# A change to a kernel

A Trainium2 kernel in raw Bass. Each change is traced through the code before it is run; then its result is given, and at the end why.

## The inputs

From the reference program:

~~~python
kernel_name = 'mk_prb_d1_jaxref_r4_5f0852'
~~~

The reference program's inputs, by name, type and shape:

~~~text
L0_attn_x: float32 [4, 512, 1024]
L0_attn_Wq: float32 [1024, 1024]
L0_attn_bq: float32 [1024]
L0_attn_Wk: float32 [1024, 1024]
L0_attn_bk: float32 [1024]
L0_attn_Wv: float32 [1024, 1024]
L0_attn_bv: float32 [1024]
L0_attn_Wo: float32 [1024, 1024]
L0_attn_bo: float32 [1024]
L0_ffn_gate_q: int32 [3584, 1024]
L0_ffn_gate_s: float32 [3584, 8]
L0_ffn_up_q: int32 [3584, 1024]
L0_ffn_up_s: float32 [3584, 8]
L0_ffn_down_q: int32 [1024, 3584]
L0_ffn_down_s: float32 [1024, 28]
~~~

## The kernel

This version passes the check below. Parts that the changes do not touch are left out, as marked.

~~~python
from contextlib import ExitStack
import numpy as np
import concourse.bass as bass
from concourse import mybir
F32 = mybir.dt.float32
F16 = mybir.dt.float16
I32 = mybir.dt.int32
ALU = mybir.AluOpType
ACT = mybir.ActivationFunctionType
AX_X = mybir.AxisListType.X
P = 128
HI, LO = 0, 1
BANK = 512
def build(nc, x_in, Wq, bq, Wk, bk, Wv, bv, Wo, bo, gate_q, gate_s, up_q, up_s, down_q, down_s, out):
    B, S, H = x_in.shape
    T = B * S
    KT = H // P
    DH = 32
    NH = H // DH
    TG = P // DH
    GROUPS = P // TG
    INTER = gate_q.shape[0]
    NI = INTER // P
    TT = T // P
    HALF = T // 2
    CHUNK = T // 4
    CT = CHUNK // P
    EPS = 1e-5
    THRESH = 0.001
    INV_SQRT_D = float(np.float32(1.0 / np.sqrt(DH)))
    W_SCALE = 64.0
    W_UNSCALE = 1.0 / W_SCALE
# ... lines 33 to 35 left out
    ctx_dram = nc.dram_tensor("ctx_scratch", [TT, P, 2, KT, P], F16).ap()
    xt_dram = nc.dram_tensor("xt_scratch", [TT, P, 2, KT, P], F16).ap()
    with ExitStack() as whole:
        def sem(name):
            return whole.enter_context(nc.semaphore(name))
        def sb(stack, name, shape, dt):
            return stack.enter_context(nc.sbuf_tensor(name, shape, dt))
        ident32 = sb(whole, "ident32", [P, P], F32)
        ident16 = sb(whole, "ident16", [P, P], F16)
        bias_o = sb(whole, "bias_o", [P, KT], F32)
        psum = whole.enter_context(nc.psum_tensor("banks", [P, 8, BANK], F32))
# ... lines 47 to 56 left out
                w_rows = sb(s1, "w_rows", [P, 4, H], F32)
            with ExitStack() as s2:
                turned = sb(s2, "turned", [P, 3, P * NH], F16)
                probs_t = sb(s2, "probs_t", [P, GROUPS * P], F16)
                stacks = sb(s2, "stacks", [P, 3, NH, 4 * DH], F16)
                s_c = sb(s2, "s_c", [P, GROUPS, DH], F32)
                p_c = sb(s2, "p_c", [P, GROUPS, DH], F32)
                p_stack = sb(s2, "p_stack", [P, GROUPS, 4, DH], F16)
                ctx_32 = sb(s2, "ctx_32", [P, KT, P], F32)
                ctx_parts = sb(s2, "ctx_parts", [P, 2, KT, P], F16)
        LOWER = 74 * 1024
# ... lines 68 to 97 left out
        w_turned = sem("w_turned")
        w_hi = sem("w_hi")
        w_lo = sem("w_lo")
# ... lines 101 to 108 left out
        xn_ready = sem("xn_ready")
        x_turned = sem("x_turned")
        x_hi = sem("x_hi")
        x_lo = sem("x_lo")
        xt_stored = sem("xt_stored")
        unit_done = sem("unit_done")
        unit_copied = sem("unit_copied")
        unit_hi = sem("unit_hi")
        unit_lo = sem("unit_lo")
        batch_done = sem("batch_done")
        batch_out = [sem("batch_out_act"), sem("batch_out_dve")]
        s_done = sem("s_done")
        s_out = sem("s_out")
        row_max = sem("row_max")
        shifted = sem("shifted")
        exp_done = sem("exp_done")
        mask_done = sem("mask_done")
        sum_done = sem("sum_done")
        recip_done = sem("recip_done")
        norm_done = sem("norm_done")
        p_hi = sem("p_hi")
        p_lo = sem("p_lo")
        pv_done = sem("pv_done")
# ... lines 132 to 159 left out
        tail_added = sem("tail_added")
        res_loaded = [sem(f"res_loaded{k}") for k in range(4)]
        y_stored = sem("y_stored")
        anchors = sem("anchors")
        def anchor(eng):
            eng.sem_inc(anchors, 1)
        block = whole.enter_context(nc.Block())
        GATE, UP, DOWN = 0, 1, 2
        Q, K, V = 0, 1, 2
        STEPS = [["T0"], ["T1"], ["T2"], ["T3"], ["T4"], ["T5"], ["T6", "T7"], ["S0"], ["S1"], ["S2"],
                 ["S3"], ["T8"], ["T9"], ["T10"], ["T11"], ["X"], [], [], [], ["T12"], ["T13", "V0"],
                 ["T14", "V1"], ["T15", "V2"], ["V3"]]
        QUARTERS = len(STEPS)
        STATS_AT, ROOT_AT, NORM_AT, SHIFT_AT, EXP_AT, MASK_AT, DIVIDE_AT, P_AT = 6, 8, 9, 10, 11, 12, 13, 15
        CONTEXT_AT = 2
        LAST_UNITS = (QUARTERS - 2) // 2
        def walk(eng, first, body):
            first()
            body(1)
            with eng.Fori(2, TT - 1) as i:
                body(i)
            body(TT - 1)
            body(TT)
        NEXT_NORM = 18
        def opening(weights, first_x, quarter, next_norm, next_x):
            for w in range(4):
                weights(w)
            first_x()
            for w in range(4, 3 * KT):
                weights(w)
                quarter(w - 4)
                if w == NEXT_NORM:
                    next_norm()
            next_x()
            for s in range(3 * KT - 4, 3 * KT):
                quarter(s)
        def steps_of(i, s):
            for name in STEPS[s]:
                kind, n = name[0], int(name[1:] or 0)
                if kind == "X":
                    if not isinstance(i, int) or i + 1 < TT:
                        yield kind, n
                else:
                    yield kind, n
        def wo_half(part, n2):
            n, k = n2 // 2, 4 * (n2 % 2)
            return wo_t[:, part, k:k + 4, n * P:(n + 1) * P]
        def wo_bank():
            return psum[:, 1, :].rearrange("p (k r) -> p k r", r=P)
        def output_bank(n):
            return n % 2 if n > KT else 0
        def projects(i):
            return not (isinstance(i, int) and i == TT)
        def wait_pos(eng, s, value):
            if not isinstance(value, int) or value > 0:
                eng.wait_ge(s, value)
        BATCH_BANK = 2
        def pair(n):
            return psum[:, 4 + 2 * n:6 + 2 * n, :].rearrange("p b c -> p (b c)")
        X_TURN = 4
        def turn_of(w):
            return w if w < X_TURN else w + 1
        def rows_landed(w):
            return 16 * (w // 4 + 1) + 48 * max(0, w // 4 + 1 - 2 * KT // 4)
        def weight_pair(w):
            n = (4, 6, 2)[turn_of(w) % 3]
            return psum[:, n:n + 2, :].rearrange("p b c -> p (b c)")
        def x_pair(i):
            return pair(1) if isinstance(i, int) and i < 2 else pair(0)
        def batch_bank(m):
            return psum[:, BATCH_BANK + m % 2, :].bitcast(F16)
        def s_pair(k):
            return k % 2
        def v_pair(k):
            return (k + 1) % 2
        def block_copies(j, k, rs, engine_copy, out_sem):
            src = pair(v_pair(k)).rearrange("p (g c) -> p g c", c=P)
            for r in rs:
                for h4 in range(TG):
                    s_ap = src[r * DH:(r + 1) * DH, :, r * DH:(r + 1) * DH]\
                        .rearrange("p g (a h) -> p h a g", h=TG)[:, h4, :, :]
                    d_ap = ctx_32[h4 * DH:(h4 + 1) * DH, :, :]\
                        .rearrange("p a (g r) -> p r a g", r=TG)[:, r, :, 8 * k:8 * k + 8]
                    last = engine_copy(d_ap, s_ap)
            last.then_inc(out_sem, 1)
        def unit_view(u):
            return unit32[:, u % 2, :].rearrange("p (h d) -> p h d", d=DH)
        def stack_view(u, part):
            mat, x0 = u // 2, (u % 2) * (NH // 2)
            places = ((0, 1) if part == HI else (2, 3)) if mat == 0 else ((0, 2) if part == HI else (1, 3))
            return [stacks[:, mat, x0:x0 + NH // 2, n * DH:(n + 1) * DH] for n in places]
        def batch_dest(eng, j, m):
            if m < 8:
                wait_pos(eng, s_done, j * 4)
            else:
                wait_pos(eng, pv_done, j * 4)
            if m >= 12:
                return probs_t[:, (m - 12) * 8 * P:(m - 11) * 8 * P]
            return turned[:, m // 4, :].rearrange("p (t x) -> p t x", x=NH)[:, :, 8 * (m % 4):8 * (m % 4) + 8]
        def batch_source(m):
            return batch_bank(m) if m >= 12 else batch_bank(m).rearrange("p (x t) -> p t x", t=P)
        FIRST_DOWN = 20
        EARLY = 16 - FIRST_DOWN // 2
        def downs(t, idx):
            if idx % 2:
                return
            if idx >= FIRST_DOWN and has_prev(t):
                yield 1, (idx - FIRST_DOWN) // 2
            if idx < FIRST_DOWN and not (isinstance(t, int) and t < 2):
                yield 2, EARLY + idx // 2
        def downs_before(t, idx):
            if idx > FIRST_DOWN:
                return 16 * (t - 1) + (idx - FIRST_DOWN + 1) // 2
            if isinstance(t, int) and t < 2:
                return 0
            return 16 * (t - 2) + (EARLY + (idx + 1) // 2)
        def adds_to(idx):
            return idx - 2 * (1 + idx // 16)
        def has_prev(t):
            return not (isinstance(t, int) and t == 0)
        def has_next(t):
            return not (isinstance(t, int) and t == NI - 1)
        OUT = -1
        LEAD = 11
        TAIL = [(NI - 2, d) for d in range(EARLY, 16)] + [(NI - 1, d) for d in range(LEAD)]
# ... lines 285 to 287 left out
        def by_pool(item):
            return item[1] % 3 == (1 if item[0] == OUT else 0)
        TAIL_FROM = 16 * (NI - 2) + EARLY
        TAIL_POOL = [item for item in TAIL if by_pool(item)]
        TAIL_FAST = [item for item in TAIL if not by_pool(item)]
        def made_by(items, half):
            return 1 + max(n for n, (t, d) in enumerate(items) if t == NI - 1 and d // 8 == half)
        TURN_UP, TURN_DOWN, TURN_GATE = 5, 11, 25
        AFTER_TURN = {(TURN_UP + 1) // 2 + EARLY, (TURN_DOWN + 1) // 2 + EARLY, (TURN_GATE + 1 - FIRST_DOWN) // 2}
        def halves_of(d):
            return (1, 0) if d in AFTER_TURN else (0, 1)
        CONV_DOWN, CONV_GATE, CONV_UP = 7, 21, 27
        LAST_USE = (30, 31, 29)
        def gu_pair(n):
            return psum[:, 2 * n:2 * n + 2, :].rearrange("p b c -> p (b c)")
        def turned_weights(mat, t):
            if mat == DOWN:
                return down_t[:, :, :, :].rearrange("p a k o -> p (a k o)")[:, bass.ds((t % 2) * KT * P, KT * P)]
            return gu_t[:, mat, :, :].rearrange("p k o -> p (k o)")
        h_flat = h_parts.rearrange("p a b c d -> p (a b c d)")
        def h_part(t, half, part):
            return h_flat[:, bass.ds((t % 2) * (4 * HALF) + (half * 2 + part) * HALF, HALF)]
        def tiles(eng, body):
            body(0)
            body(1)
            with eng.Fori(2, NI - 1) as t:
                body(t)
            body(NI - 1)
        @block.tensor
        def _(pe):
            mm, turn = nc.tensor.matmul, nc.tensor.transpose
            pe.wait_ge(const_ready, 2)
            def weights(w):
# ... lines 321 to 328 left out
                for k in range(KT):
                    last = turn(weight_pair(w)[:, k * P:(k + 1) * P], w_rows[:, w % 4, k * P:(k + 1) * P],
                                ident32[:])
                last.then_inc(w_turned, 1)
            def turn_x(i):
                pe.wait_ge(xn_ready, i + 1)
# ... lines 335 to 352 left out
                for k in ks:
                    for n, (wp, xp) in enumerate(((HI, HI), (LO, HI), (HI, LO))):
                        at = (i % 2) * (2 * KT * P) + (xp * KT + k) * P
                        last = mm(psum[:, u % 2, :], xt_tile[:, :, :].rearrange("p a b -> p (a b)")[:, bass.ds(at, P)],
                                  wt[:, u // 2, wp, k, (u % 2) * BANK:(u % 2 + 1) * BANK],
                                  start=(k == 0 and n == 0), stop=(k == KT - 1 and n == 2))
                if s % 4 == 3:
                    last.then_inc(unit_done, 1)
            def batch(j, m):
                if m < 12 and m % 4 == 0:
                    pe.wait_ge(unit_lo, j * 6 + (2 * (m // 4) + 2))
                if m >= 12:
                    pe.wait_ge(p_lo, j * 4 + (m - 12 + 1))
                wait_pos(pe, batch_out[m % 2], j * 8 + m // 2)
                for n in range(8):
                    x = 8 * (m % 4) + n
                    src = stacks[:, m // 4, x, :] if m < 12 else p_stack[:, x, :, :].rearrange("p a b -> p (a b)")
                    last = turn(batch_bank(m)[:, n * P:(n + 1) * P], src, ident16[:])
                last.then_inc(batch_done, 1)
            def scores(j, k):
                if k == 0:
                    pe.wait_ge(batch_out[0], j * 8 + 4)
                    pe.wait_ge(batch_out[1], j * 8 + 4)
                    wait_pos(pe, pv_out[0], j * 4)
                    wait_pos(pe, pv_out[1], j * 4)
                elif k >= 2:
                    pe.wait_ge(s_out, j * 4 + (k - 1))
                for n in range(8):
                    at = (8 * k + n) * P
                    last = mm(pair(s_pair(k))[:, n * P:(n + 1) * P], turned[:, Q, at:at + P],
                              turned[:, K, at:at + P], start=True, stop=True)
                last.then_inc(s_done, 1)
            def head_products(j, k):
                if k == 0:
                    pe.wait_ge(batch_out[0], j * 8 + 6)
                    pe.wait_ge(batch_out[1], j * 8 + 6)
                    pe.wait_ge(s_out, j * 4 + 4)
                elif k == 1:
                    if not isinstance(j, int):
                        pe.wait_ge(x_lo, j + 3)
                        pe.wait_ge(x_hi, j + 3)
                    else:
                        pe.wait_ge(x_lo, min(j + 3, TT))
                        pe.wait_ge(x_hi, min(j + 3, TT))
                else:
                    pe.wait_ge(pv_out[0], j * 4 + (k - 1))
                    pe.wait_ge(pv_out[1], j * 4 + (k - 1))
                pe.wait_ge(batch_out[k % 2], j * 8 + (6 + k // 2 + 1))
                for n in range(8):
                    at = (8 * k + n) * P
                    last = mm(pair(v_pair(k))[:, n * P:(n + 1) * P], turned[:, V, at:at + P],
                              probs_t[:, at:at + P], start=True, stop=True)
                last.then_inc(pv_done, 1)
            def first_quarter(s):
                pe.wait_ge(w_hi, 4 * (s // 4) + 4)
                pe.wait_ge(w_lo, 4 * (s // 4) + 4)
                project(0, s)
            def turn_wo(n2):
                n, half = n2 // 2, n2 % 2
                pe.wait_ge(wo_loaded[n % 2], 16 * (n // 2 + 1))
                if n2 == 0:
                    pe.wait_ge(unit_copied, TT * 6)
                else:
                    pe.wait_ge(wo_hi, n2)
                    pe.wait_ge(wo_lo, n2)
                for k in range(4):
                    last = turn(psum[:, 1, k * P:(k + 1) * P],
                                wo_rows[:, n % 2, (4 * half + k) * P:(4 * half + k + 1) * P], ident32[:])
                last.then_inc(wo_turned, 1)
            def output_unit(n, ks):
# ... lines 423 to 436 left out
                if ks[-1] == KT - 1:
                    last.then_inc(proj_done, 1)
            def tile_2(i):
                for s in range(QUARTERS):
                    if projects(i):
                        project(i, s)
                    else:
                        if s < 2 * KT:
                            turn_wo(s)
                        if s >= 2:
                            output_unit(s // 2 - 1, range(4 * (s % 2), 4 * (s % 2) + 4))
                    for kind, n in steps_of(i, s):
                        if kind == "X":
                            turn_x(i + 1)
                        elif kind == "T":
                            batch(i - 1, n)
                        elif kind == "S":
                            scores(i - 1, n)
                        else:
                            head_products(i - 1, n)
            walk(pe, lambda: opening(weights, lambda: turn_x(0), first_quarter, lambda: None,
                             lambda: turn_x(1)), tile_2)
            def turn_q(mat, t, downs_made):
                pe.wait_ge(q_conv[mat], t + 1)
                wait_pos(pe, down_copied, 2 * downs_made - 1)
                bank = psum[:, 6, :].bitcast(F16)
                for k in range(KT):
                    last = turn(bank[:, k * P:(k + 1) * P], q_16[:, mat, k * P:(k + 1) * P], ident16[:])
                last.then_inc(q_turned[mat], 1)
            for n in range(LAST_UNITS, 4 * KT):
                if n == 4 * KT - 1:
                    pe.wait_ge(pv_out[0], TT * 4)
                    pe.wait_ge(pv_out[1], TT * 4)
                    turn_q(GATE, 0, 0)
                    pe.wait_ge(q_ready[GATE], 1)
# ... lines 472 to 489 left out
            def down_operands(t, d):
                if d == 0:
                    pe.wait_ge(q_ready[DOWN], t + 1)
                if d % 8 == 0:
                    pe.wait_ge(h_lo, t * 2 + (d // 8 + 1))
            def down_half(bank, t, d, c):
                half, ho = d // 8, d % 8
                weights = down_t[:, :, :, :].rearrange("p a k o -> p (a k o)")
                for part in (HI, LO):
                    at = (t % 2) * (4 * HALF) + ((half * 2 + part) * HALF + c * BANK)
                    last = mm(psum[:, bank, :], weights[:, bass.ds((t % 2) * (KT * P) + ho * P, P)],
                              h_flat[:, bass.ds(at, BANK)], start=(part == HI), stop=(part == LO))
                return last
            def down(t, d, n, order, order_before, turned=None):
                down_operands(t, d)
                for c in order:
                    wait_pos(pe, down_copied, 2 * n + (order_before.index(c) - 1))
                    if c == 0 and turned:
                        pe.wait_ge(q_ready[turned[0]], turned[1])
                    down_half(6 + c, t, d, c).then_inc(down_done, 1)
            pe.wait_ge(proj_out, 4 * KT)
# ... lines 511 to 531 left out
            def turn_out(u, pair_at, done, halves):
                for k in range(KT):
                    last = turn(psum[:, pair_at + k // 4, (k % 4) * P:(k % 4 + 1) * P],
                                acc[:, u // 8, k, (u % 8) * P:(u % 8 + 1) * P], ident32[:])
                    if k == KT - 1 or (halves and k == KT // 2 - 1):
                        last.then_inc(done, 1)
# ... lines 538 to 562 left out
        def _(act):
            run = nc.scalar.activation
            def weights(w):
                act.wait_ge(w_turned, w + 1)
                run(wt[:, w // KT, HI, :, (w % KT) * P:(w % KT + 1) * P],
                    weight_pair(w).rearrange("p (k r) -> p k r", r=P), ACT.Copy,
                    scale=W_SCALE).then_inc(w_hi, 1)
            def root(i):
                act.wait_ge(ln_var, i + 1)
                run(ln_small[:, 3:4], ln_small[:, 2:3], ACT.Sqrt).then_inc(ln_std, 1)
            def x_part(i):
                act.wait_ge(x_turned, i + 1)
                wait_pos(act, xt_stored, i * 16 - 16)
                wait_pos(act, unit_done, i * 6 - 6)
                flat = xt_tile[:, :, :].rearrange("p a b -> p (a b)")
                run(flat[:, bass.ds((i % 2) * (2 * KT * P), KT * P)], x_pair(i), ACT.Copy).then_inc(x_hi, 1)
            def unit_part(i, u):
                act.wait_ge(unit_copied, i * 6 + (u + 1))
                if not isinstance(i, int) or i:
                    act.wait_ge(batch_done, i * 16 + (4 * (u // 2) - 12))
                dst, src = stack_view(u, HI), unit_view(u)
                for n in range(2):
                    last = run(dst[n], src, ACT.Copy)
                last.then_inc(unit_hi, 1)
            def batch_copy(j, m):
                act.wait_ge(batch_done, j * 16 + (m + 1))
                dst = batch_dest(act, j, m)
                run(dst, batch_source(m), ACT.Copy).then_inc(batch_out[0], 1)
            def scores_out(j, k):
                act.wait_ge(s_done, j * 4 + (k + 1))
                if k == 0:
                    wait_pos(act, mask_done, j)
                src = pair(s_pair(k)).rearrange("p (g c) -> p g c", c=P)
                for r in range(TG):
                    last = run(s_c[r * DH:(r + 1) * DH, 8 * k:8 * k + 8, :],
                               src[r * DH:(r + 1) * DH, :, r * DH:(r + 1) * DH], ACT.Copy, scale=INV_SQRT_D)
                last.then_inc(s_out, 1)
            def exponentials(j):
                act.wait_ge(shifted, j + 1)
                run(p_c[:], p_c[:], ACT.Exp).then_inc(exp_done, 1)
            def prob_hi(j, q):
                if q == 0:
                    act.wait_ge(norm_done, j + 1)
                wait_pos(act, batch_done, j * 16 + (q - 3))
                for n in range(2):
                    last = run(p_stack[:, 8 * q:8 * q + 8, n, :], p_c[:, 8 * q:8 * q + 8, :], ACT.Copy)
                last.then_inc(p_hi, 1)
            def context_hi(j):
                act.wait_ge(pv_out[0], j * 4 + 4)
                act.wait_ge(pv_out[1], j * 4 + 4)
                wait_pos(act, ctx_stored, j * 16)
                run(ctx_parts[:, HI, :, :], ctx_32[:], ACT.Copy).then_inc(ctx_hi, 1)
            def head_copies(j, k):
                act.wait_ge(pv_done, j * 4 + (k + 1))
                if k == 0:
                    wait_pos(act, ctx_lo, j)
                block_copies(j, k, (0, 1), lambda d, s: run(d, s, ACT.Copy), pv_out[0])
            def wo_part(n2):
                act.wait_ge(wo_turned, n2 + 1)
                if n2 == 0:
                    act.wait_ge(unit_done, 6 * TT)
                run(wo_half(HI, n2), wo_bank(), ACT.Copy, scale=W_SCALE).then_inc(wo_hi, 1)
            def output_out(n):
                c, ho = n // KT, n % KT
                act.wait_ge(proj_done, n + 1)
                run(acc[:, c // 2, ho, (c % 2) * CHUNK:(c % 2 + 1) * CHUNK], psum[:, output_bank(n), :], ACT.Identity,
                    bias=bias_o[:, ho:ho + 1], scale=W_UNSCALE).then_inc(proj_out, 1)
            def tile_2(i):
                for s in range(QUARTERS):
                    if s == CONTEXT_AT and not (isinstance(i, int) and i == 1):
                        context_hi(i - 2)
                    if not projects(i):
                        if s < 2 * KT:
                            wo_part(s)
                        if s > 2 and s % 2:
                            output_out(s // 2 - 1)
                    for kind, n in steps_of(i, s):
                        if kind == "X":
                            x_part(i + 1)
                        elif kind == "T" and n % 2 == 0:
                            batch_copy(i - 1, n)
                        elif kind == "S":
                            scores_out(i - 1, n)
                        elif kind == "V":
                            head_copies(i - 1, n)
                    if s == ROOT_AT and (not isinstance(i, int) or i + 1 < TT):
                        root(i + 1)
                    if s == EXP_AT:
                        exponentials(i - 1)
                    if s == P_AT:
                        for q in range(4):
                            prob_hi(i - 1, q)
                    if s % 4 == 3 and projects(i):
                        unit_part(i, s // 4)
                if not projects(i):
                    context_hi(i - 1)
            root(0)
            def first_quarter(s):
                if s % 4 == 0 and s:
                    unit_part(0, s // 4 - 1)
                if s == QUARTERS - 1:
                    unit_part(0, 5)
            walk(act, lambda: opening(weights, lambda: x_part(0), first_quarter, lambda: root(1),
                              lambda: x_part(1)), tile_2)
            def conv(mat, t):
                act.wait_ge(q_loaded[mat], t * 16 + 16)
                wait_pos(act, q_turned[mat], t)
                run(q_16[:, mat, :], q_raw[:, mat, :], ACT.Copy).then_inc(q_conv[mat], 1)
            def keep(mat, t):
                act.wait_ge(q_turned[mat], t + 1)
                if mat == GATE:
                    wait_pos(act, gu_done, t * 32 - 16)
                if mat == UP:
                    wait_pos(act, gu_done, t * 32)
                if mat == DOWN:
                    wait_pos(act, down_done, t * 32 - 32)
                run(turned_weights(mat, t), psum[:, 6, :].bitcast(F16), ACT.Copy)\
                    .then_inc(q_ready[mat], 1)
            act.wait_ge(xt_stored, 16 * TT)
            act.wait_ge(ctx_lo, TT)
            for n in range(LAST_UNITS, 4 * KT):
                if n == 4 * KT - 4:
# ... lines 685 to 691 left out
            def first_group(t, mat, half):
                acc_of, scale = (g_acc, gate_scale) if mat == GATE else (u_acc, up_scale)
                act.wait_ge(gu_done, t * 32 + (16 * mat + half + 1))
                if mat == UP:
                    wait_pos(act, h_done, t * 2 + (half - 1))
                else:
                    wait_pos(act, silu_done, t * 2 + (half - 1))
                anchor(act)
                run(acc_of[:, half, :], gu_pair((16 * mat + half) % 3), ACT.Copy,
                    scale=scale[:, :, :].rearrange("p t k -> p (t k)")[:, bass.ds(t * KT, 1)]).then_inc(gu_first, 1)
            def silu(t, half):
                act.wait_ge(gu_added, t * 28 + (12 + half + 1))
                wait_pos(act, h_lo, t * 2 + (half - 1))
                wait_pos(act, h_hi, t * 2 + (half - 1))
                run(h_sb[:, half, :], g_acc[:, half, :], ACT.Silu).then_inc(silu_done, 1)
            def hidden_hi(t, half):
                act.wait_ge(h_done, t * 2 + (half + 1))
                run(h_part(t, half, HI), h_sb[:, half, :], ACT.Copy).then_inc(h_hi, 1)
            def down_copy(t, d, n, order):
                scale = 1.0
                if not (isinstance(t, int) and t == OUT):
                    scale = down_scale[:, :, :].rearrange("p h t -> p (h t)")[:, bass.ds(t + (d % 8) * NI, 1)]
                act.wait_ge(down_added, n + 1)
                buffer = (n if isinstance(n, int) else d) % 2
                for m, c in enumerate(order):
                    act.wait_ge(down_done, 2 * n + (m + 1))
                    anchor(act)
                    run(down_tmp[:, buffer, c * BANK:(c + 1) * BANK], psum[:, 6 + c, :], ACT.Copy, scale=scale)\
                        .then_inc(down_copied, 1)
# ... lines 721 to 750 left out
        def _(dve):
            v = nc.vector
            def layer_stats(i):
                dve.wait_ge(x_loaded, i * 16 + 16)
                for c in range(2):
                    v.bn_stats(stats[:, c, :], x_tile[:, c * 512:(c + 1) * 512]).then_inc(ln_stats, 1)
                dve.wait_ge(ln_stats, i * 2 + 2)
                anchor(dve)
                v.bn_aggr(ln_small[:, 0:2], stats[:, :, :]).then_inc(ln_mv, 1)
                dve.wait_ge(ln_mv, i + 1)
                v.tensor_scalar(ln_small[:, 2:3], ln_small[:, 1:2], EPS, None, ALU.add).then_inc(ln_var, 1)
            def layer_norm(i):
                dve.wait_ge(ln_std, i + 1)
                v.reciprocal(ln_small[:, 4:5], ln_small[:, 3:4]).then_inc(ln_rstd, 1)
                dve.wait_ge(ln_rstd, i + 1)
                v.tensor_scalar(x_tile[:], x_tile[:], ln_small[:, 0:1], ln_small[:, 4:5],
                                ALU.subtract, ALU.mult).then_inc(xn_ready, 1)
            def x_part(i):
                flat = xt_tile[:, :, :].rearrange("p a b -> p (a b)")
                dve.wait_ge(x_hi, i + 1)
                v.tensor_tensor(flat[:, bass.ds((i % 2) * (2 * KT * P) + KT * P, KT * P)], x_pair(i),
                                flat[:, bass.ds((i % 2) * (2 * KT * P), KT * P)], ALU.subtract).then_inc(x_lo, 1)
            def weights(w):
                at = slice((w % KT) * P, (w % KT + 1) * P)
                dve.wait_ge(w_hi, w + 1)
                v.scalar_tensor_tensor(out=wt[:, w // KT, LO, :, at],
                                       in0=weight_pair(w).rearrange("p (k r) -> p k r", r=P), scalar=W_SCALE,
                                       in1=wt[:, w // KT, HI, :, at], op0=ALU.mult,
                                       op1=ALU.subtract).then_inc(w_lo, 1)
            def unit_copy(i, u):
                dve.wait_ge(unit_done, i * 6 + (u + 1))
                wait_pos(dve, unit_lo, i * 6 + (u - 1))
                v.scalar_tensor_tensor(out=unit32[:, u % 2, :], in0=psum[:, u % 2, :], scalar=W_UNSCALE,
                                       in1=bias_qkv[:, u // 2, (u % 2) * BANK:(u % 2 + 1) * BANK],
                                       op0=ALU.mult, op1=ALU.add).then_inc(unit_copied, 1)
            def batch_copy(j, m):
                dve.wait_ge(batch_done, j * 16 + (m + 1))
                dst = batch_dest(dve, j, m)
                v.tensor_copy(dst, batch_source(m)).then_inc(batch_out[1], 1)
            def over_heads(ap):
                return ap.rearrange("p (g a) -> p g a", a=1).broadcast_to((P, GROUPS, DH))
            def softmax_shift(j):
                dve.wait_ge(s_out, j * 4 + 4)
                v.tensor_reduce(sums[:, 0, :], s_c[:], AX_X, ALU.max).then_inc(row_max, 1)
                dve.wait_ge(row_max, j + 1)
                wait_pos(dve, p_lo, j * 4)
                v.tensor_tensor(p_c[:], s_c[:], over_heads(sums[:, 0, :]), ALU.subtract).then_inc(shifted, 1)
            def softmax_mask(j):
                dve.wait_ge(exp_done, j + 1)
                v.scalar_tensor_tensor(out=p_c[:], in0=s_c[:], scalar=THRESH, in1=p_c[:],
                                       op0=ALU.is_gt, op1=ALU.mult).then_inc(mask_done, 1)
                dve.wait_ge(mask_done, j + 1)
                v.tensor_reduce(sums[:, 1, :], p_c[:], AX_X, ALU.add).then_inc(sum_done, 1)
            def softmax_divide(j):
                dve.wait_ge(sum_done, j + 1)
                v.reciprocal(sums[:, 2, :], sums[:, 1, :]).then_inc(recip_done, 1)
                dve.wait_ge(recip_done, j + 1)
                v.tensor_tensor(p_c[:], p_c[:], over_heads(sums[:, 2, :]), ALU.mult).then_inc(norm_done, 1)
            def head_copies(j, k):
                dve.wait_ge(pv_done, j * 4 + (k + 1))
                if k == 0:
                    wait_pos(dve, ctx_lo, j)
                block_copies(j, k, (2, 3), lambda d, s: v.tensor_copy(d, s), pv_out[1])
            def wo_part(n2):
                dve.wait_ge(wo_hi, n2 + 1)
                v.scalar_tensor_tensor(out=wo_half(LO, n2), in0=wo_bank(), scalar=W_SCALE, in1=wo_half(HI, n2),
                                       op0=ALU.mult, op1=ALU.subtract).then_inc(wo_lo, 1)
            def tile_2(i):
                more = not isinstance(i, int) or i + 1 < TT
                for s in range(QUARTERS):
                    if s % 4 == 3 and projects(i):
                        unit_copy(i, s // 4)
                    if not projects(i) and s < 2 * KT:
                        wo_part(s)
                    for kind, n in steps_of(i, s):
                        if kind == "X":
                            x_part(i + 1)
                        elif kind == "T" and n % 2:
                            batch_copy(i - 1, n)
                        elif kind == "V":
                            head_copies(i - 1, n)
                    if s == STATS_AT and more:
                        layer_stats(i + 1)
                    if s == NORM_AT and more:
                        layer_norm(i + 1)
                    if s == SHIFT_AT:
                        softmax_shift(i - 1)
                    if s == MASK_AT:
                        softmax_mask(i - 1)
                    if s == DIVIDE_AT:
                        softmax_divide(i - 1)
            layer_stats(0)
            layer_norm(0)
            def first_quarter(s):
                if s == 4:
                    dve.wait_ge(bias_loaded, 4 * 16)
                    dve.wait_ge(bias_turned, 1)
                if s % 4 == 0 and s:
                    unit_copy(0, s // 4 - 1)
                if s == QUARTERS - 1:
                    unit_copy(0, 5)
            def next_norm():
                layer_stats(1)
                layer_norm(1)
# ... lines 855 to 870 left out
            def hidden(t, half):
                dve.wait_ge(silu_done, t * 2 + (half + 1))
                dve.wait_ge(gu_added, t * 28 + (26 + half + 1))
                v.tensor_tensor(h_sb[:, half, :], h_sb[:, half, :], u_acc[:, half, :], ALU.mult).then_inc(h_done, 1)
            def hidden_lo(t, half):
                dve.wait_ge(h_hi, t * 2 + (half + 1))
                v.tensor_tensor(h_part(t, half, LO), h_sb[:, half, :], h_part(t, half, HI), ALU.subtract)\
                    .then_inc(h_lo, 1)
            def tile(t):
                if has_prev(t):
                    hidden(t - 1, 0)
                    hidden(t - 1, 1)
                for idx in range(32):
                    if idx // 2 % 8:
                        add_group(t, idx)
                    if idx in (16, 17) and has_prev(t):
                        hidden_lo(t - 1, idx - 16)
# ... lines 888 to 906 left out
        def _(pool):
            g = nc.gpsimd
            g.memset(ident32[:], 0.0).then_inc(const_mem, 1)
            g.memset(ident16[:], 0.0).then_inc(const_mem, 1)
            pool.wait_ge(const_mem, 2)
            for m in (ident32, ident16):
# ... lines 913 to 915 left out
            g.tensor_copy(bias_qkv[:, 2, :].rearrange("p (d h) -> p d h", h=NH),
                          unit32[:, :, :].rearrange("p a n -> p (a n)").rearrange("p (h d) -> p d h", d=DH))\
                .then_inc(bias_turned, 1)
            def lo_part(dst, src, hi):
                return g.tensor_tensor(dst, src, hi, ALU.subtract)
            def unit_part(i, u):
                pool.wait_ge(unit_hi, i * 6 + (u + 1))
                src, hi = unit_view(u), stack_view(u, HI)
                for n in range(2):
                    last = lo_part(stack_view(u, LO)[n], src, hi[n])
                last.then_inc(unit_lo, 1)
            def prob_lo(j, q):
                pool.wait_ge(p_hi, j * 4 + (q + 1))
                at = slice(8 * q, 8 * q + 8)
                for n in range(2):
                    last = lo_part(p_stack[:, at, 2 + n, :], p_c[:, at, :], p_stack[:, at, n, :])
                last.then_inc(p_lo, 1)
            def context_lo(j):
                pool.wait_ge(ctx_hi, j + 1)
                lo_part(ctx_parts[:, LO, :, :], ctx_32[:], ctx_parts[:, HI, :, :]).then_inc(ctx_lo, 1)
            def tile_2(i):
                for s in range(QUARTERS):
                    if s == P_AT:
                        for q in range(4):
                            prob_lo(i - 1, q)
                    if s % 4 == 3 and projects(i):
                        unit_part(i, s // 4)
                context_lo(i - 1)
            def first_units():
                for u in range(6):
                    unit_part(0, u)
            walk(pool, first_units, tile_2)
            pool.sem_inc(down_added, 2)
            def add_down(at, half, ho):
                pool.wait_ge(down_copied, at * 2 + 2)
                pool.wait_ge(down_added, at + 1)
                buffer = (at if isinstance(at, int) else 8 * half + ho) % 2
                g.tensor_tensor(acc[:, half, ho, :], acc[:, half, ho, :], down_tmp[:, buffer, :],
                                ALU.add).then_inc(down_added, 1)
# ... lines 955 to 959 left out
            for n, (t, d) in enumerate(TAIL_POOL):
                at = TAIL_FROM + n
                if t == OUT:
                    pool.wait_ge(down_copied, at * 2 + 2)
                    pool.wait_ge(res_loaded[d // 4], 16)
                    g.tensor_tensor(x_res[:, d, :], x_res[:, d, :], down_tmp[:, at % 2, :], ALU.add)\
# ... lines 966 to 969 left out
        def _(sp):
            sp.dma_start(x_tile[:], x_rows[0:P, :]).then_inc(x_loaded, 16)
            def load_w(w):
                if w >= 4:
                    sp.wait_ge(w_turned, w - 3)
                if w < 2 * KT:
                    sp.dma_start(w_rows[:, w % 4, :], (Wq, Wk)[w // KT][(w % KT) * P:(w % KT + 1) * P, :])\
                        .then_inc(w_loaded[w % 4], 16)
                else:
                    by_dim = Wv.rearrange("(h d) k -> d h k", d=DH)
                    for n in range(TG):
                        sp.dma_start(w_rows[n * NH:(n + 1) * NH, w % 4, :], by_dim[(w % KT) * TG + n, :, :])\
                            .then_inc(w_loaded[w % 4], 16)
            def load_x(i):
                sp.wait_ge(x_turned, i)
                sp.dma_start(x_tile[:], x_rows[bass.ds(i * P, P), :]).then_inc(x_loaded, 16)
            def store_xt(i):
                sp.wait_ge(x_lo, i + 1)
                anchor(sp)
                src = xt_tile[:, :, :].rearrange("p a b -> p (a b)")[:, bass.ds((i % 2) * (2 * KT * P), 2 * KT * P)]
                sp.dma_start(xt_dram.rearrange("t p a k c -> t p (a k c)")[bass.ds(i, 1), :, :]
                             .rearrange("t p c -> (t p) c"), src).then_inc(xt_stored, 16)
            for w in range(8):
                load_w(w)
# ... lines 994 to 996 left out
            sp.dma_start(bias_o[:], bo.rearrange("(g p) -> p g", p=P),
                         allow_slow_non_contiguous=True).then_inc(bias_loaded, 16)
            for w in range(8, 3 * KT):
                load_w(w)
                if w == 12:
                    store_xt(0)
                    load_x(1)
            def store_context(j):
                sp.wait_ge(ctx_lo, j + 1)
                anchor(sp)
                sp.dma_start(ctx_dram.rearrange("t p a k c -> t p (a k c)")[bass.ds(j, 1), :, :]
                             .rearrange("t p c -> (t p) c"),
                             ctx_parts[:, :, :, :].rearrange("p a k c -> p (a k c)")).then_inc(ctx_stored, 16)
            def load_context(c):
                sp.dma_start(ctx_t[c % 2].rearrange("p t a k c -> p t (a k c)"),
                             ctx_dram[c * CT:(c + 1) * CT].rearrange("t p a k c -> p t (a k c)"))\
                    .then_inc(ctx_loaded[c % 2], 16)
            def load_wo(n):
                if n >= 2:
                    sp.wait_ge(wo_turned, 2 * (n - 1))
                sp.dma_start(wo_rows[:, n % 2, :], Wo[n * P:(n + 1) * P, :]).then_inc(wo_loaded[n % 2], 16)
            def tile_2(i):
                if not isinstance(i, int) or i + 1 < TT:
                    load_x(i + 1)
                    store_xt(i + 1)
                if not projects(i):
                    for n in range(2, KT):
                        load_wo(n)
                    sp.wait_ge(unit_done, 6 * TT)
                    load_context(1)
                if isinstance(i, int) and i == TT - 1:
                    sp.wait_ge(unit_done, 6 * (TT - 1) + 2)
                    load_wo(0)
                    load_wo(1)
                    sp.wait_ge(ctx_stored, 16 * 2 * CT)
                    load_context(0)
                store_context(i - 1)
            walk(sp, lambda: store_xt(1), tile_2)
            sp.wait_ge(ctx_stored, 16 * TT)
            sp.wait_ge(xt_stored, 16 * TT)
            sp.wait_ge(pv_done, 4 * TT)
            for dst, s_in in ((gate_scale, gate_s), (up_scale, up_s)):
                sp.dma_start(dst[:], s_in.rearrange("(t p) g -> p t g", p=P)).then_inc(scales_loaded, 16)
            sp.dma_start(down_scale[:], down_s.rearrange("(h p) t -> p h t", p=P)).then_inc(scales_loaded, 16)
            for c in range(4):
                if c < 2:
                    sp.wait_ge(proj_done, KT * (c + 1))
# ... lines 1044 to 1048 left out
            def load_q(mat, t):
                wait_pos(sp, q_conv[mat], t)
                anchor(sp)
                if mat == DOWN:
                    sp.dma_start(q_raw[:, DOWN, :].rearrange("p (h i) -> p h i", i=P),
                                 down_q[:, bass.ds(t * P, P)].rearrange("(h p) i -> p h i", p=P))\
                        .then_inc(q_loaded[mat], 16)
                else:
                    src = gate_q if mat == GATE else up_q
                    sp.dma_start(q_raw[:, mat, :], src[bass.ds(t * P, P), :]).then_inc(q_loaded[mat], 16)
            for mat in (GATE, UP, DOWN):
                load_q(mat, 0)
# ... lines 1061 to 1068 left out
            for u in range(TT):
# ... lines 1070 to 1073 left out
                sp.dma_start(out_rows[u * P:(u + 1) * P, :], x_res[:, u, :]).then_inc(y_stored, 16)
            sp.wait_ge(y_stored, 16 * TT)
_INS = ["L0_attn_x", "L0_attn_Wq", "L0_attn_bq", "L0_attn_Wk", "L0_attn_bk", "L0_attn_Wv", "L0_attn_bv",
        "L0_attn_Wo", "L0_attn_bo", "L0_ffn_gate_q", "L0_ffn_gate_s", "L0_ffn_up_q", "L0_ffn_up_s",
        "L0_ffn_down_q", "L0_ffn_down_s"]
_OUTS = [((4, 512, 1024), "float32")]
def kernel(**inputs):
# ... lines 1081 to 1086 left out
    for name in _INS:
        a = _np.ascontiguousarray(inputs[name])
        arrays[f"in_{name}_dram"] = a
        args.append(nc.dram_tensor(f"in_{name}_dram", a.shape, _mybir.dt.from_np(a.dtype), kind="ExternalInput").ap())
    for i, (shape, dtype) in enumerate(_OUTS):
        dt = _mybir.dt.from_np(_np.dtype(dtype))
        args.append(nc.dram_tensor(f"out_{i}_dram", shape, dt, kind="ExternalOutput").ap())
# ... lines 1094 to 1098 left out
~~~

## The check

Each version is built for the chip and then run in the instruction-level simulator with its race detector on. The run must end, and the outputs must be finite and agree with the reference within bounds. A version can fail by a data race, a semaphore race, a deadlock, NaN or inf, wrong values, a read of memory that it has not written, or a refusal by the build. The simulator fills memory that was never written with NaN and refuses most reads of bytes that still belong to an earlier tile.

## Change 1, to the kernel above

~~~diff
--- before.py
+++ after.py
@@ -115,6 +115,8 @@
         unit_copied = sem("unit_copied")
         unit_hi = sem("unit_hi")
         unit_lo = sem("unit_lo")
+        k_turned = sem("k_turned")
+        p_turned = [sem(f"p_turned{k}") for k in range(4)]
         batch_done = sem("batch_done")
         batch_out = [sem("batch_out_act"), sem("batch_out_dve")]
         s_done = sem("s_done")
@@ -166,11 +168,10 @@
         block = whole.enter_context(nc.Block())
         GATE, UP, DOWN = 0, 1, 2
         Q, K, V = 0, 1, 2
-        STEPS = [["T0"], ["T1"], ["T2"], ["T3"], ["T4"], ["T5"], ["T6", "T7"], ["S0"], ["S1"], ["S2"],
-                 ["S3"], ["T8"], ["T9"], ["T10"], ["T11"], ["X"], [], [], [], ["T12"], ["T13", "V0"],
-                 ["T14", "V1"], ["T15", "V2"], ["V3"]]
+        STEPS = [["T0"], ["T1"], ["T2"], ["T3"], [], ["S0"], ["S1"], ["S2"], ["S3"], ["T4"], ["T5"], ["T6"],
+                 ["T7"], [], ["X"], [], [], [], [], ["V0"], ["V1"], ["V2"], ["V3"], []]
         QUARTERS = len(STEPS)
-        STATS_AT, ROOT_AT, NORM_AT, SHIFT_AT, EXP_AT, MASK_AT, DIVIDE_AT, P_AT = 6, 8, 9, 10, 11, 12, 13, 15
+        STATS_AT, ROOT_AT, NORM_AT, SHIFT_AT, EXP_AT, MASK_AT, DIVIDE_AT, P_AT = 4, 6, 7, 8, 9, 10, 11, 13
         CONTEXT_AT = 2
         LAST_UNITS = (QUARTERS - 2) // 2
         def walk(eng, first, body):
@@ -248,16 +249,18 @@
             mat, x0 = u // 2, (u % 2) * (NH // 2)
             places = ((0, 1) if part == HI else (2, 3)) if mat == 0 else ((0, 2) if part == HI else (1, 3))
             return [stacks[:, mat, x0:x0 + NH // 2, n * DH:(n + 1) * DH] for n in places]
+        k_turns = turned[:, K, :].rearrange("p (x t) -> p x t", t=P)
+        def batch_matrix(m):
+            return Q if m < 4 else V
         def batch_dest(eng, j, m):
-            if m < 8:
+            if batch_matrix(m) == Q:
                 wait_pos(eng, s_done, j * 4)
             else:
                 wait_pos(eng, pv_done, j * 4)
-            if m >= 12:
-                return probs_t[:, (m - 12) * 8 * P:(m - 11) * 8 * P]
-            return turned[:, m // 4, :].rearrange("p (t x) -> p t x", x=NH)[:, :, 8 * (m % 4):8 * (m % 4) + 8]
+            return turned[:, batch_matrix(m), :].rearrange("p (t x) -> p t x", x=NH)\
+                [:, :, 8 * (m % 4):8 * (m % 4) + 8]
         def batch_source(m):
-            return batch_bank(m) if m >= 12 else batch_bank(m).rearrange("p (x t) -> p t x", t=P)
+            return batch_bank(m).rearrange("p (x t) -> p t x", t=P)
         FIRST_DOWN = 20
         EARLY = 16 - FIRST_DOWN // 2
         def downs(t, idx):
@@ -359,20 +362,18 @@
                 if s % 4 == 3:
                     last.then_inc(unit_done, 1)
             def batch(j, m):
-                if m < 12 and m % 4 == 0:
-                    pe.wait_ge(unit_lo, j * 6 + (2 * (m // 4) + 2))
-                if m >= 12:
-                    pe.wait_ge(p_lo, j * 4 + (m - 12 + 1))
-                wait_pos(pe, batch_out[m % 2], j * 8 + m // 2)
+                mat = batch_matrix(m)
+                if m % 4 == 0:
+                    pe.wait_ge(unit_lo, j * 6 + (2 * mat + 2))
+                wait_pos(pe, batch_out[m % 2], j * 4 + m // 2)
                 for n in range(8):
-                    x = 8 * (m % 4) + n
-                    src = stacks[:, m // 4, x, :] if m < 12 else p_stack[:, x, :, :].rearrange("p a b -> p (a b)")
-                    last = turn(batch_bank(m)[:, n * P:(n + 1) * P], src, ident16[:])
+                    last = turn(batch_bank(m)[:, n * P:(n + 1) * P], stacks[:, mat, 8 * (m % 4) + n, :], ident16[:])
                 last.then_inc(batch_done, 1)
             def scores(j, k):
                 if k == 0:
-                    pe.wait_ge(batch_out[0], j * 8 + 4)
-                    pe.wait_ge(batch_out[1], j * 8 + 4)
+                    pe.wait_ge(batch_out[0], j * 4 + 2)
+                    pe.wait_ge(batch_out[1], j * 4 + 2)
+                    pe.wait_ge(k_turned, j * 16 + 16)
                     wait_pos(pe, pv_out[0], j * 4)
                     wait_pos(pe, pv_out[1], j * 4)
                 elif k >= 2:
@@ -380,12 +381,12 @@
                 for n in range(8):
                     at = (8 * k + n) * P
                     last = mm(pair(s_pair(k))[:, n * P:(n + 1) * P], turned[:, Q, at:at + P],
-                              turned[:, K, at:at + P], start=True, stop=True)
+                              k_turns[:, :, TG * (8 * k + n):TG * (8 * k + n + 1)], start=True, stop=True)
                 last.then_inc(s_done, 1)
             def head_products(j, k):
                 if k == 0:
-                    pe.wait_ge(batch_out[0], j * 8 + 6)
-                    pe.wait_ge(batch_out[1], j * 8 + 6)
+                    pe.wait_ge(batch_out[0], j * 4 + 4)
+                    pe.wait_ge(batch_out[1], j * 4 + 4)
                     pe.wait_ge(s_out, j * 4 + 4)
                 elif k == 1:
                     if not isinstance(j, int):
@@ -397,7 +398,7 @@
                 else:
                     pe.wait_ge(pv_out[0], j * 4 + (k - 1))
                     pe.wait_ge(pv_out[1], j * 4 + (k - 1))
-                pe.wait_ge(batch_out[k % 2], j * 8 + (6 + k // 2 + 1))
+                pe.wait_ge(p_turned[k], j * 16 + 16)
                 for n in range(8):
                     at = (8 * k + n) * P
                     last = mm(pair(v_pair(k))[:, n * P:(n + 1) * P], turned[:, V, at:at + P],
@@ -578,24 +579,26 @@
                 run(flat[:, bass.ds((i % 2) * (2 * KT * P), KT * P)], x_pair(i), ACT.Copy).then_inc(x_hi, 1)
             def unit_part(i, u):
                 act.wait_ge(unit_copied, i * 6 + (u + 1))
-                if not isinstance(i, int) or i:
-                    act.wait_ge(batch_done, i * 16 + (4 * (u // 2) - 12))
+                if u // 2 == K:
+                    wait_pos(act, k_turned, i * 16)
+                elif not isinstance(i, int) or i:
+                    act.wait_ge(batch_done, i * 8 + (2 * (u // 2) - 4))
                 dst, src = stack_view(u, HI), unit_view(u)
                 for n in range(2):
                     last = run(dst[n], src, ACT.Copy)
                 last.then_inc(unit_hi, 1)
             def batch_copy(j, m):
-                act.wait_ge(batch_done, j * 16 + (m + 1))
+                act.wait_ge(batch_done, j * 8 + (m + 1))
                 dst = batch_dest(act, j, m)
                 run(dst, batch_source(m), ACT.Copy).then_inc(batch_out[0], 1)
             def scores_out(j, k):
                 act.wait_ge(s_done, j * 4 + (k + 1))
                 if k == 0:
                     wait_pos(act, mask_done, j)
-                src = pair(s_pair(k)).rearrange("p (g c) -> p g c", c=P)
+                src = pair(s_pair(k)).rearrange("p (g h r) -> p g r h", r=TG, h=NH)
                 for r in range(TG):
                     last = run(s_c[r * DH:(r + 1) * DH, 8 * k:8 * k + 8, :],
-                               src[r * DH:(r + 1) * DH, :, r * DH:(r + 1) * DH], ACT.Copy, scale=INV_SQRT_D)
+                               src[r * DH:(r + 1) * DH, :, r, :], ACT.Copy, scale=INV_SQRT_D)
                 last.then_inc(s_out, 1)
             def exponentials(j):
                 act.wait_ge(shifted, j + 1)
@@ -603,7 +606,7 @@
             def prob_hi(j, q):
                 if q == 0:
                     act.wait_ge(norm_done, j + 1)
-                wait_pos(act, batch_done, j * 16 + (q - 3))
+                wait_pos(act, p_turned[q], j * 16)
                 for n in range(2):
                     last = run(p_stack[:, 8 * q:8 * q + 8, n, :], p_c[:, 8 * q:8 * q + 8, :], ACT.Copy)
                 last.then_inc(p_hi, 1)
@@ -784,7 +787,7 @@
                                        in1=bias_qkv[:, u // 2, (u % 2) * BANK:(u % 2 + 1) * BANK],
                                        op0=ALU.mult, op1=ALU.add).then_inc(unit_copied, 1)
             def batch_copy(j, m):
-                dve.wait_ge(batch_done, j * 16 + (m + 1))
+                dve.wait_ge(batch_done, j * 8 + (m + 1))
                 dst = batch_dest(dve, j, m)
                 v.tensor_copy(dst, batch_source(m)).then_inc(batch_out[1], 1)
             def over_heads(ap):
@@ -1007,6 +1010,25 @@
                 sp.dma_start(ctx_dram.rearrange("t p a k c -> t p (a k c)")[bass.ds(j, 1), :, :]
                              .rearrange("t p c -> (t p) c"),
                              ctx_parts[:, :, :, :].rearrange("p a k c -> p (a k c)")).then_inc(ctx_stored, 16)
+            def turn_k(i):
+                if isinstance(i, int) and i == 0:
+                    sp.wait_ge(w_turned, 3 * KT)
+                sp.wait_ge(unit_lo, i * 6 + (2 * K + 2))
+                anchor(sp)
+                wait_pos(sp, s_done, i * 4)
+                anchor(sp)
+                sp.dma_start_transpose(k_turns, stacks[:, K, :, :].rearrange("p x c -> p (x c)"))\
+                    .then_inc(k_turned, 16)
+            def turn_probs(j, q):
+                sp.wait_ge(p_lo, j * 4 + (q + 1))
+                if q == 0:
+                    anchor(sp)
+                    wait_pos(sp, pv_done, j * 4)
+                anchor(sp)
+                at = slice(8 * q, 8 * q + 8)
+                sp.dma_start_transpose(probs_t[:, :].rearrange("p (g c) -> p g c", c=P)[:, at, :],
+                                       p_stack[:, at, :, :].rearrange("p g n h -> p (g n h)"))\
+                    .then_inc(p_turned[q], 16)
             def load_context(c):
                 sp.dma_start(ctx_t[c % 2].rearrange("p t a k c -> p t (a k c)"),
                              ctx_dram[c * CT:(c + 1) * CT].rearrange("t p a k c -> p t (a k c)"))\
@@ -1018,10 +1040,18 @@
             def tile_2(i):
                 if not isinstance(i, int) or i + 1 < TT:
                     load_x(i + 1)
+                if not isinstance(i, int) or i > 1:
+                    store_context(i - 2)
+                if not isinstance(i, int) or i + 1 < TT:
                     store_xt(i + 1)
                 if not projects(i):
                     for n in range(2, KT):
                         load_wo(n)
+                for q in range(4):
+                    turn_probs(i - 1, q)
+                if projects(i):
+                    turn_k(i)
+                if not projects(i):
                     sp.wait_ge(unit_done, 6 * TT)
                     load_context(1)
                 if isinstance(i, int) and i == TT - 1:
@@ -1030,8 +1060,11 @@
                     load_wo(1)
                     sp.wait_ge(ctx_stored, 16 * 2 * CT)
                     load_context(0)
-                store_context(i - 1)
-            walk(sp, lambda: store_xt(1), tile_2)
+            def first_tile():
+                turn_k(0)
+                store_xt(1)
+            walk(sp, first_tile, tile_2)
+            store_context(TT - 1)
             sp.wait_ge(ctx_stored, 16 * TT)
             sp.wait_ge(xt_stored, 16 * TT)
             sp.wait_ge(pv_done, 4 * TT)
~~~

### Trace

1. Hunks, in order.
- Semaphores: adds `k_turned` and `p_turned[0..3]`.
- `STEPS` is reordered: eight T batches instead of sixteen. The `*_AT` constants move earlier.
- `k_turns`, `batch_matrix`, `batch_dest`, `batch_source`: K is viewed as `(x t)`. T0-3 are Q and T4-7 are V.
- PE `batch`, `scores`, `head_products`: factors 8 become 4, K is read strided, and there are new DMA waits.
- ACT `unit_part`, `batch_copy`, `scores_out`, `prob_hi`: new counts and a new score layout.
- DVE `batch_copy`: factor 16 becomes 8.
- SP: `turn_k` and `turn_probs` are added, `store_context` is moved, and the first tile changes.

2. Step table. The first row has 12 entries (T0-T3, empty, S0-S3, T4, T5, T6). The second also has 12 (T7, empty, X, four empty, V0-V3, empty). `QUARTERS` stays 24 and `LAST_UNITS` stays 11. S0 is at s=5, S3 at 8, T4 at 9, T7 at 12, X at 14 and V0 at 19. `P_AT` is 13.

3. Batch counts. Eight batches per tile give four to each copier. `batch(j, 7)` waits `batch_out[1] >= j*4+3`, which is the copy of T5, the last reader of bank 3. For j=0, m=0 there is no wait, as the opening has drained bank 2: `project(0, s)` is behind `w_lo`. `scores` needs `j*4+2` from each copier (T0,T2 and T1,T3), and products need `j*4+4`. V batch 4 waits `unit_lo >= j*6+6`, since mat=2. The counts agree.

4. Does anything overwrite stacks early? For Q, ACT waits `batch_done >= i*8-4 = (i-1)*8+4`, so T0-T3 of tile i-1 are done. For V (u//2=2) it waits i*8, all of them. For K it waits `k_turned >= i*16`, meaning transposes 0..i-1 have landed. For i=0 neither branch waits, and nothing earlier reads. The LO halves follow on Pool behind `unit_hi`. Closed by `wait_pos(act, k_turned, i * 16)`.

5. K data path. `turn_k(i)` waits `unit_lo >= i*6+4`: units 0-3 are complete, LO included, and Pool itself waited for HI. The source is [128, 4096] fp16 and the destination is [128, 32, 128]: block x holds component c on partitions and token t along the row. The Trainium skill requires for the DMA transpose an HWDGE issuer, SBUF destination, 2-byte dtype and a partition count divisible by 16; SP, fp16 and 128 meet these. The 32-byte start follows for each matrix offset of 8192 bytes if `turned` starts aligned; its base is not printed. All transposes come from SP, so there is no second stream.

6. Overwrites of `turned[:, K]`. `turn_k(i)` waits `s_done >= 4*i`, so all scores of i-1 have read it. At i=0 the region lies in `s2`, which reuses the space of `s1`, where `w_rows` lives. Could K's transpose overwrite rows still being turned? `sp.wait_ge(w_turned, 3 * KT)` demands 24, the last weight turn, and PE is the only printed reader of `w_rows`. Closed by that line.

7. Score layout. Stationary Q columns are t*32+x. Moving K for group g is `k_turns[:, :, 4g:4g+4]`, shape 128x32x4, output column h*4+r. The element count is 128, equal to the output's, though its rank is three. The stride lies along the row, so partitions come from dim 0 alone. `scores_out` splits 1024 columns as g=8, h=32, r=4 and takes `[:, r, :]` on rows r*32..r*32+31. This selects the same-token block, ordered by h as before. With g=31 the slice is 124:128, in bounds. Operand places (Q 0,1/2,3; K 0,2/1,3) are untouched.

8. Probability path. `turn_probs(j,q)` reads 8 groups, 1024 columns, each block [token-row, (n h)], and writes `probs_t[(n h), g, token-row]`, what the PE turn produced. It waits `p_lo >= 4j+q+1`, and q=0 also waits `pv_done >= 4j`; later q values are behind it on SP. `prob_hi(j,q)` waits `p_turned[q] >= 16j` before rewriting `p_stack`. `head_products(j,k)` waits `p_turned[k] >= 16j+16`. k and q both cover groups 8k..8k+7, so they match.

9. Can two DMAs in flight share one of these semaphores, the hazard the Trainium skill's DMA page warns of? `turn_k(i)` follows `s_done >= 4i`, and scores of i-1 waited `k_turned >= 16i`. So the earlier transpose has landed before the next is issued. For `p_turned[q]`, `pv_done >= 4j` implies the previous product waits passed. Each of the four q has its own semaphore. No mixed counts.

10. SP order and deadlock, tile 1: `load_x(2)` needs `x_turned >= 2` from the opening. Then `store_xt(2)` waits X at s=14, `turn_probs(0,*)` waits P at s=13, and `turn_k(1)` waits K units at s=15. PE first needs `p_turned` at s=19, after X, so there is no cycle. `turn_k(0)` sits in `first_tile` and needs only the opening's weight turns and units; PE needs it at tile 1, s=5.

11. Middle tile i=7: `store_context(5)` waits `ctx_lo >= 6`. Pool's `context_lo(5)` at the end of tile 6 waits for ACT `context_hi(5)` at tile 7, s=2. That waits `ctx_stored >= 80`, stores 0-4; store 4 was issued in SP's tile 6. ACT's only work before s=2 is T0, whose `unit_lo` was raised before Pool blocked. No cycle.

12. Last tiles. At i=15 the stores issued are 0..13, so `ctx_stored >= 128` can be met. At i=16: `store_context(14)` needs ACT s=2, whose `wo_part(0)`, `wo_part(1)` use rows loaded in tile 15. `load_wo(7)` waits `wo_turned >= 12`, met by s=11. `turn_probs(15,*)` needs the s=13 work only; `load_context(1)` follows, needed for output unit 8 at s=18, before V0 at s=19. P work does not depend on PE beyond S3. `store_context(15)` after the walk pairs with `context_hi(15)`, which needs 15 stores. All contexts 0..15 are stored once.

13. Softmax and norm order. Stats 4, root 6, norm 7, shift 8 after S3, exp 9, mask 10, divide 11, P 13. At s=9 ACT copies T4 before exp. PE's T5 and T6 wait only on copies already earlier in each queue: T6 needs T4's copy. DVE's `unit_copy(i,2)` precedes divide and needs PE s=11, which needs only T5's predecessors. Progress holds.

14. PSUM pairs. V0 writes pair 1 after `s_out >= 4j+4`; V1 writes pair 0 after x parts j+3. X comes after the scores as before. The rest of `turn_x` and the start of `project` are left out and unchanged; the verdict does not rest on them.

15. Later phase: the printed FFN start waits `pv_done >= 64`, and each product follows its probability transpose; the K transposes precede scores. No printed batch count retains the old 16 or 8.

16. Weighing: every moved access has a matching wait. The riskiest is the SBUF-to-SBUF transpose into `k_turns`, over former `w_rows` space and read strided. The data hazards on its destination close at `w_turned` 24, `s_done` 4i and `k_turned` 16j+16. What remains is the builder's acceptance of the 3-D transpose destination and moving operand, on which the Trainium skill does not say. The forecast is a pass.

Verdict before the run: it passes the check (chance of passing: 77 in 100).

### Result

The version passed the check. It also gave the right result on a Trainium2 chip.

## Why change 1 passed

A near version failed with a data race:

~~~text
RaceCondition: Single-core race (core 0)
WRITE(turned) without proper synchronization with prior op READ(w_rows) which is PE instruction #293, but this WRITE is only synchronized with PE instructions through #272. The current op is SDMA packets on HWDGE queue of SP (qSPDynamicHW) engines 0,1,2,3,4,5,6,7,8,9,10,11,12,13,14,15 (#55 on engine 0).
Prior Instruction I-452 :  PE Matmult wait:S[w_lo]>=20 out=[dt.float32@banks_set+1024:[[4096, 128], [1, 128]]] in=[dt.float32@ident32_set:[[128, 128], [1, 128]], dt.float32@w_rows_set+2048:[[4096, 128], [1, 128]]] start_tensor_calc=True stop_tensor_calc=True is_transpose=True tile_size=(128, 128) tile_position=(0, 0) 
[cut]
~~~

From that version to this one:

~~~diff
--- before.py
+++ after.py
@@ -1012,7 +1012,10 @@
                              ctx_parts[:, :, :, :].rearrange("p a k c -> p (a k c)")).then_inc(ctx_stored, 16)
             def turn_k(i):
+                if isinstance(i, int) and i == 0:
+                    sp.wait_ge(w_turned, 3 * KT)
                 sp.wait_ge(unit_lo, i * 6 + (2 * K + 2))
                 anchor(sp)
                 wait_pos(sp, s_done, i * 4)
+                anchor(sp)
                 sp.dma_start_transpose(k_turns, stacks[:, K, :, :].rearrange("p x c -> p (x c)"))\
                     .then_inc(k_turned, 16)
@@ -1042,4 +1045,7 @@
                 if not isinstance(i, int) or i + 1 < TT:
                     store_xt(i + 1)
+                if not projects(i):
+                    for n in range(2, KT):
+                        load_wo(n)
                 for q in range(4):
                     turn_probs(i - 1, q)
@@ -1047,6 +1053,4 @@
                     turn_k(i)
                 if not projects(i):
-                    for n in range(2, KT):
-                        load_wo(n)
                     sp.wait_ge(unit_done, 6 * TT)
                     load_context(1)
~~~

The easiest break was the first K transpose. Its destination, `turned[:, K]`, overlays space that `w_rows` used. `turn_k(0)` waits `unit_lo >= 4`, and unit 3 ends with quarter 15, which `opening` issues just after `weights(19)`. ACT runs `unit_part(0, 3)` only after its `weights(20)`, which waits `w_turned >= 21`, so w 20 is ordered too. That leaves the turns of w 21 to 23 unordered with the DMA. `sp.wait_ge(w_turned, 3 * KT)` demands 24 and covers them.

The near version lacks that line. Its message names WRITE(turned) by the SP queue against READ(w_rows) by I-452, a PE transpose. `w_rows_set+2048` is slot 2, and `wait:S[w_lo]>=20` with the output at bank 2 fits w = 22. It reports PE #293 read while synchronisation reached only #272. The rule comes from the message and the code: a DMA write needs a wait that covers another engine's last read of the old bytes.

The same diff moves `load_wo(n)` for n 2 to 7 ahead of `turn_probs`. In the old order SP waits for `p_lo` of tile 15. ACT reaches `prob_hi` only after `wo_part(4)`, and that needs rows from `load_wo(2)`, queued behind SP's wait. By the code this is a cycle, likely hidden behind the race; not run separately. The order in this version avoids it.

The trace in hindsight. The forecast was right. Step 6 decided it: it asked who still reads `w_rows` and closed on the 24.

Step 12 is false in "P work does not depend on PE beyond S3". In tile 16 ACT runs `wo_part(0)` to `wo_part(13)` before `prob_hi` at s=13, so it waits `wo_turned >= 14`; PE must turn Wo through row block 6. The conclusion survives because the `load_wo` loop precedes `turn_probs`.

Step 5 rested on the unprinted base of `turned`, and step 6 assumed the overlay, which the near message confirms. The pass settles step 16's doubt about the 3-D transpose destination and the rank-three moving operand in the builder; the chip run gave the right result too.

To carry over. When a PE transpose is replaced by a DMA from another queue into reused SBUF, check that queue's waits against the last reader of the old bytes in the first trip. In the last trip, check that no load the waited-for engines need is queued behind the new wait.
